# A change to a kernel

A Trainium2 kernel in raw Bass. Each change is traced through the code before it is run; then its result is given, and at the end why.

## The inputs

From the reference program:

~~~python
kernel_name = 'mk_vit_tower_postln_d1_tok_img1024_r4_bcb6dd'
~~~

The reference program's inputs, by name, type and shape:

~~~text
x: float32 [16, 3, 96, 96]
L0_tok_W: float32 [256, 768]
L0_tok_b: float32 [256]
L0_tok_cls_token: float32 [1, 1, 256]
L0_tok_pos_embedding: float32 [1, 37, 256]
L0_attn_ln1_g: float32 [256]
L0_attn_ln1_b: float32 [256]
L0_attn_ln2_g: float32 [256]
L0_attn_ln2_b: float32 [256]
L0_attn_q_U: float32 [256, 16, 48]
L0_attn_q_V: float32 [16, 48, 16]
L0_attn_q_b: float32 [16, 16]
L0_attn_k_U: float32 [256, 16, 48]
L0_attn_k_V: float32 [16, 48, 16]
L0_attn_k_b: float32 [16, 16]
L0_attn_v_U: float32 [256, 16, 48]
L0_attn_v_V: float32 [16, 48, 16]
L0_attn_v_b: float32 [16, 16]
L0_attn_out_U: float32 [256, 192]
L0_attn_out_V: float32 [192, 256]
L0_attn_out_b: float32 [256]
L0_attn_fc1_U: float32 [256, 128]
L0_attn_fc1_V: float32 [128, 1024]
L0_attn_fc1_b: float32 [1024]
L0_attn_fc2_U: float32 [1024, 128]
L0_attn_fc2_V: float32 [128, 256]
L0_attn_fc2_b: float32 [256]
L0_ffn_gate_w: float32 [15, 256]
L0_ffn_fc1_w: float32 [15, 512, 256]
L0_ffn_fc1_b: float32 [15, 512]
L0_ffn_geglu_mult: float32 [15, 256]
L0_ffn_fc2_w: float32 [15, 256, 256]
L0_ffn_fc2_b: float32 [15, 256]
L0_ffn_s_fc1_w: float32 [1024, 256]
L0_ffn_s_fc1_b: float32 [1024]
L0_ffn_s_geglu_mult: float32 [512]
L0_ffn_s_fc2_w: float32 [256, 512]
L0_ffn_s_fc2_b: float32 [256]
~~~

## The kernel

This version passes the check below. Parts that the changes do not touch are left out, as marked.

~~~python
from contextlib import ExitStack
import numpy as np
import concourse.bass as bass
from concourse import mybir
F32 = mybir.dt.float32
BF16 = mybir.dt.bfloat16
I32 = mybir.dt.int32
U32 = mybir.dt.uint32
ACT = mybir.ActivationFunctionType
ALU = mybir.AluOpType
AX = mybir.AxisListType
P = 128
B, CH, IMG, PATCH = 16, 3, 96, 16
NPATCH = (IMG // PATCH) ** 2
S = NPATCH + 1
# ... lines 16 to 20 left out
D = 256
DC = D // P
KP = CH * PATCH * PATCH // P
EC = 256 + B * NPATCH
# ... lines 25 to 34 left out
E, TOPK, F, FS = 15, 3, 256, 512
# ... lines 36 to 42 left out
GROUPS = (3, 3, 3, 3, 2, 2)
# ... lines 44 to 48 left out
TT = 5
# ... lines 50 to 57 left out
SUM_BANK = (6, 7, 5, 4, 3)
WARMS = 9
LOG_COLS = 20
NEWTON = 3
BIG = 3e38
TM = 64
PT = P // TM
NT = ((T * TOPK - E) // TM + E + PT - 1) // PT
NTT = NT * PT
# ... lines 67 to 73 stand in the diff
LESS_TO = (3, 6, 10, E)
MULT_POOL, MULT_MLP = 5, 7
EARLY = 8
_v = 0
def _col(n):
    global _v
    _v += n
    return _v - n
C_TOKB, C_POS, C_CLS = _col(DC), _col(DC * S), _col(DC)
C_LN1G, C_LN1B, C_LN2G, C_LN2B = _col(DC), _col(DC), _col(DC), _col(DC)
C_QB, C_KB, C_VB = _col(DC), _col(DC), _col(DC)
C_FC1B, C_RES = _col(FIC), _col(2 * DC)
NVEC = _v
_v = 0
C_ID, C_BLK, C_GRP, C_CAUS, C_ROWS, C_HEAD = _col(P), _col(HR), _col(DC * G3), _col(S), _col(RB * 4), _col(H)
NCST = _v
_v = 0
C_TRI, C_IOTA, C_TILE, C_128E, C_CA = _col(P), _col(P), _col(NTT), _col(E), _col(E)
# ... lines 92 to 97 stand in the diff
    ctx = ExitStack()
    with ctx:
        def sb(name, shape, dt=F32):
            return ctx.enter_context(nc.sbuf_tensor(name, shape, dt))
        def sem(name):
            return ctx.enter_context(nc.semaphore(name))
        emb_mem = sb("embed_sb", [P, KP * EC])
        emb = emb_mem[:, :].rearrange("p (k n) -> p k n", k=KP)
        tw_sb, pt_sb = emb[:, :, 0:D], emb[:, :, D:EC]
        pt_mem, tw_mem = emb_mem[:, 0:KP * B * NPATCH], emb_mem[:, KP * B * NPATCH:KP * EC]
# ... lines 108 to 156 left out
        nw_i = sb("nw_i", [P, QT], I32)
# ... lines 158 to 188 left out
        mult = sb("mult", [P, E * FC])
        rte = sb("rte", [P, NRTE])
        tri_bf = sb("tri_bf", [P, P], BF16)
        ones_bf = sb("ones_bf", [P, P], BF16)
        zrow = sb("zrow", [P, D])
        mask = sb("mask", [P, TT + 1, E], BF16)
        rank = sb("rank", [P, TT * E])
        over = sb("over", [P, 5, E])
        over_i = sb("over_i", [P, E], I32)
        slot = sb("slot", [P, TT * E])
# ... lines 199 to 205 stand in the diff
        owner_i = sb("owner_i", [P, NOVER], I32)
        tab = sb("tab", [P, 2, NT])
        gather_i = sb("gather_i", [P, NT], U32)
        dest_i = sb("dest_i", [P, NT], U32)
        stats = sb("stats", [P, TT, 6])
        moments = sb("moments", [P, TT, 2])
        dev = sb("dev", [P, 3, TT])
        hm = pt_mem[:, 0:FIC * HT].rearrange("p (f t) -> p f t", f=FIC)
        z1 = tw_mem[:, 0:T].rearrange("p (n t) -> p n t", n=NH)
        z2 = tw_mem[:, T:2 * T].rearrange("p (n t) -> p n t", n=NH)
        xg = pt_mem[:, 0:NXG * D].rearrange("p (i d) -> p i d", i=NXG)
        hot = pt_mem[:, NXG * D:NXG * D + TOPK * TT * P // 2].bitcast(BF16).rearrange("p (q s) -> p q s", q=TOPK * TT)
        hot_mem = tw_mem[:, 0:TOPK * TT * 4 * NT // 2].bitcast(BF16)
# ... lines 219 to 225 stand in the diff
        aT = cT_mem[:, 2 * D:4 * D].rearrange("p (a f s) -> p a f s", a=2, f=FC)
        gel_r = h1_mem[:, 0:2 * F].rearrange("p (a f) -> p a f", a=2)
        a_r = h1_mem[:, 2 * F:4 * F].rearrange("p (a f) -> p a f", a=2)
        rows_st = ln_mem[:, 0:TT * D].rearrange("p (t d) -> p t d", t=TT)
        ys = ln_mem[:, TT * D:(TT + NYS) * D].rearrange("p (i d) -> p i d", i=NYS)
        f2u_mem = f2u[:, :, :].rearrange("p f r -> p (f r)")
        h3_mem = h3[:, :, :].rearrange("p c t -> p (c t)")
        copy_w1 = [stage_mem[:, 0:W1C], stage_mem[:, WC:WC + W1C], pt_mem[:, NXG * D:NXG * D + W1C],
                   f1v[:, 0:W1C], xn_mem[:, 0:W1C], h0_mem[:, 0:W1C]]
        copy_w2 = [stage_mem[:, W1C:WC], stage_mem[:, WC + W1C:2 * WC], pt_mem[:, NXG * D + W1C:NXG * D + WC],
                   f2u_mem[:, 0:W2C], f2u_mem[:, W2C:2 * W2C], h3_mem[:, 0:W2C]]
        yr = wres[:, 0:TT * TOPK * D].rearrange("p (t k d) -> p t k d", t=TT, k=TOPK)
# ... lines 238 to 243 left out
        ps = ctx.enter_context(nc.psum_tensor("ps", [P, 8, 512], F32))
# ... lines 245 to 252 left out
        ld_xg = [sem(f"ld_xg{j}") for j in range(NXG)]
# ... lines 254 to 268 left out
        z2_mm, z2_done, mo_mm, mo_done = sem("z2_mm"), sem("z2_done"), sem("mo_mm"), sem("mo_done")
        lg_mm, gt, top_done = sem("lg_mm"), sem("gate_chain"), sem("top_done")
        gt_exp = sem("gate_exp")
        g_mm, x_mm, gel_done, t1_done = sem("g_mm"), sem("x_mm"), sem("gel_done"), sem("t1_done")
        y_mm, y_done = sem("y_mm"), sem("y_done")
        scaled, scaled_a = sem("scaled"), sem("scaled_act")
        ld_row = [sem(f"ld_row{j}") for j in range(ROWS_AHEAD)]
        less_done = sem("less_done")
        xr_mm, xr_out = sem("xr_mm"), sem("xr_out")
# ... lines 278 to 283 stand in the diff
        fin_mm, fin_st, fin, fin_sd, fin_rs, fin_out = (
            sem(n) for n in ("fin_mm", "fin_st", "fin", "fin_sd", "fin_rs", "fin_out"))
        class Norm:
            def __init__(self, name, *banks, steps):
                self.banks = banks
                self.sq = sem(name + "_sq")
                self.var, self.sd, self.rs = sem(name + "_var"), sem(name + "_sd"), sem(name + "_rs")
                self.bc = sem(name + "_bc")
                self.out = sem(name + "_out") if "out" in steps else None
# ... lines 293 to 297 left out
        VAR = 384
        def half(t, n):
            return t[:, :, n * HT:(n + 1) * HT]
        def mm(o, w, x, start=True, stop=True):
            return nc.tensor.matmul(o, w, x, start=start, stop=stop)
# ... lines 303 to 305 left out
        def keys_block(eng, p, par, u, c):
            return eng.tensor_tensor(
                kblk[:, par, u, c],
                kT[:, c, bass.ds(p * (2 * S) + u * S, S)].unsqueeze(1).to_broadcast([P, HR, S]),
                cst[:, C_BLK:C_BLK + HR].unsqueeze(2).to_broadcast([P, HR, S]), ALU.mult)
# ... lines 311 to 323 left out
        def less_first(pool, e):
# ... lines 325 to 327 left out
            for c in range(DC):
                nc.gpsimd.tensor_tensor(w1(e, c), w1(e, c), row, ALU.subtract).then_inc(less_done, 1)
# ... lines 330 to 336 left out
        def read_rows(eng, t):
            rows = P if t < TT - 1 else LAST
            at = NT * P + t * P * TOPK
            eng.dma_start(yr[0:rows, t], y_dram[at:at + rows * TOPK, :].rearrange("(r k) d -> r k d", k=TOPK)) \
# ... lines 341 to 344 left out
        def _(sp):
# ... lines 346 to 366 left out
            def load_row(e):
                if e >= ROWS_AHEAD:
                    sp.wait_ge(less_done, DC * (e - ROWS_AHEAD + 1))
                sp.dma_start(row_of(e), experts[e * P:e * P + 1, 0:2 * F].to_broadcast([P, 2 * F])) \
# ... lines 371 to 377 left out
            sp.dma_start(rte[:, :], rtes).then_inc(ld_rte, 16)
# ... lines 379 to 428 left out
        def _(pool):
# ... lines 430 to 434 left out
            def stage_values(p, par):
# ... lines 436 to 439 left out
                for c in range(DC):
                    for u in range(2):
                        pool.tensor_tensor(
                            vst[:, par, c, u].rearrange("p (r s) -> p r s", r=G3),
                            vT[:, c, bass.ds(p * (2 * S) + u * S, S)].unsqueeze(1).to_broadcast([P, G3, S]),
                            cst[:, C_GRP + c * G3:C_GRP + (c + 1) * G3].unsqueeze(2).to_broadcast([P, G3, S]),
# ... lines 446 to 448 left out
            for b in range(RB):
                nc.gpsimd.tensor_tensor(
                    vx[:, :, b], vr_sb[:, :, b].unsqueeze(2).to_broadcast([P, 3 * DC, 4, DH]),
                    cst[:, C_ROWS + 4 * b:C_ROWS + 4 * b + 4].unsqueeze(1).unsqueeze(3).to_broadcast([P, 3 * DC, 4, DH]),
# ... lines 453 to 480 left out
            def sums(n):
                pool.wait_ge(op_done, DC * (n + 1))
                pool.tensor_tensor(half(hs, n), xc[:, n], half(h1, n), ALU.add).then_inc(sum_done, 1)
# ... lines 484 to 494 left out
            pool.tensor_copy(tri_bf[:, :], rte[:, C_TRI:C_TRI + P]).then_inc(tri_done, 1)
# ... lines 496 to 507 left out
            def gather(i):
                if i >= NXG:
                    pool.wait_ge(xt_mm, i - NXG + 1)
                pool.indirect_dma_start(
                    out=xg[:, i % NXG], out_offset=None, in_=x_dram[:, :],
                    in_offset=bass.IndirectOffsetOnAxis(ap=gather_i[:, column(i):column(i) + 1], axis=0),
                ).then_inc(ld_xg[i % NXG], 16)
            def scatter(i):
                if i == 0:
                    pool.wait_ge(idx_done, 2)
                pool.wait_ge(ys_done, i + 1)
                pool.indirect_dma_start(
                    out=y_dram[:, :],
                    out_offset=bass.IndirectOffsetOnAxis(ap=dest_i[:, column(i):column(i) + 1], axis=0),
                    in_=ys[:, i % NYS], in_offset=None,
                ).then_inc(st_y[i % NYS], 16)
            pool.wait_ge(idx_done, 1)
            pool.wait_ge(st_x, 48)
            for i in range(NXG):
                gather(i)
            for i in range(NT):
                if i + NXG < NT:
                    gather(i + NXG)
# ... lines 531 to 535 left out
        def _(act):
# ... lines 537 to 540 left out
            def std(ln, n):
                act.wait_ge(ln.var, n + 1)
                nc.scalar.activation(sd[:, n], ps[:, ln.banks[n], VAR:VAR + QT], ACT.Sqrt,
# ... lines 544 to 663 left out
            def unit(k, u, e, n):
                j = u % 2
                act.wait_ge(g_mm, k + 1)
                if k >= 2:
                    act.wait_ge(t1_done, k - 1)
# ... lines 669 to 696 left out
            def diagonal(q):
                if q == 0:
                    act.wait_ge(idx_done, 2)
                    act.wait_ge(pick_done, 1)
                nc.scalar.activation(diag[:, q], ident, ACT.Copy, scale=picked[:, 1, q:q + 1]).then_inc(diag_done, 1)
            tile_in(0)
            tile_in(1)
            for j in range(0, NT, 2):
# ... lines 705 to 710 left out
                for q in range(max(j - 4, 0), min(max(j - 2, 0), TOPK * TT)):
# ... lines 712 to 729 left out
        def _(dve):
            nc.vector.memset(fill[:, :], 0.0).then_inc(init_done, 1)
            nc.vector.memset(eps_t[:, :], EPS).then_inc(init_done, 1)
            nc.vector.memset(spr[:, :], 0.0).then_inc(spread_done, 1)
            nc.vector.memset(ones_d, 1.0 / D).then_inc(spread_done, 1)
            dve.wait_ge(spread_done, 1)
            for q in range(NQ):
                nc.vector.memset(spr[SQ * q:SQ * q + 1, q * P:(q + 1) * P], 1.0).then_inc(spread_done, 1)
            nc.vector.memset(comb[:, :, :], 1.0).then_inc(init_done, 1)
            nc.vector.memset(lg[:, :, :], -BIG).then_inc(init_done, 1)
# ... lines 740 to 745 stand in the diff
            nc.vector.tensor_copy(caus_bf[:, :].rearrange("p (h s) -> p h s", h=HC),
                                  cst[:, C_CAUS:C_CAUS + S].unsqueeze(1).to_broadcast([P, HC, S])).then_inc(init_done, 1)
            for u in range(2):
                nc.vector.tensor_copy(v3[:, u, :, DH], cst[0:G3 * S, C_HEAD:C_HEAD + H]).then_inc(init_done, 1)
            dve.wait_ge(ld_vec, 16)
            pos = vec[:, C_POS:C_POS + DC * S].rearrange("p (c s) -> p c s", c=DC)
            for c in range(DC):
                hv = h0[:, c, :].rearrange("p (b s) -> p b s", b=B)
                nc.vector.tensor_scalar(hv[:, :, 0], pos[:, c, 0:1].to_broadcast([P, B]),
                                        vec[:, C_CLS + c:C_CLS + c + 1], None, ALU.add).then_inc(emb_done, 1)
            for n in range(NH):
                for c in range(DC):
                    dve.wait_ge(emb_mm, 2 * n + c + 1)
                    hv = h0[:, c, :].rearrange("p (b s) -> p b s", b=B)
                    nc.vector.scalar_tensor_tensor(
# ... lines 761 to 763 left out
                        pos[:, c, 1:S].unsqueeze(1).to_broadcast([P, HB, NPATCH]),
                        ALU.add, ALU.add).then_inc(emb_done, 1)
            def centre(n):
                dve.wait_ge(mean_mm, n + 1)
                nc.vector.tensor_tensor(
                    xc[:, n], half(h0, n),
                    ps[:, 6 + n, 0:HT].unsqueeze(1).to_broadcast([P, DC, HT]),
                    ALU.subtract).then_inc(centred_h0, 1)
            def centre_biases():
                dve.wait_ge(mean_mm, NH + 1)
                nc.vector.tensor_tensor(
                    res_b[:, :, :], vec[:, C_RES:C_RES + 2 * DC].rearrange("p (c v) -> p c v", c=DC),
                    ps[:, 3, 0:2].unsqueeze(1).to_broadcast([P, DC, 2]), ALU.subtract).then_inc(centred_h0, 1)
            def centre_weights():
                dve.wait_ge(ld_out, 32)
                nc.vector.tensor_reduce(w_sum[0:RO, 0:2], ov_sb[:, :, :], AX.X, ALU.add).then_inc(w_cen, 1)
                dve.wait_ge(ld_mlp, 96)
                nc.vector.tensor_reduce(w_sum[:, 2:3], f2v[:, :], AX.X, ALU.add).then_inc(w_cen, 1)
                dve.wait_ge(w_cen, 1)
                nc.vector.scalar_tensor_tensor(
                    ov_sb[:, :, :], w_sum[0:RO, 0:2].unsqueeze(2).to_broadcast([RO, 2, D]), -1.0 / D, ov_sb[:, :, :],
                    ALU.mult, ALU.add).then_inc(w_cen, 1)
                dve.wait_ge(w_cen, 2)
                nc.vector.scalar_tensor_tensor(
                    f2v[:, :], w_sum[:, 2:3].to_broadcast([P, D]), -1.0 / D, f2v[:, :],
                    ALU.mult, ALU.add).then_inc(w_cen, 1)
# ... lines 790 to 801 left out
            def inverse_root(ln, n):
                y, t = nw[:, 1], nw[:, 2]
                dve.wait_ge(ln.var, n + 1)
                var = ps[:, ln.banks[n], VAR:VAR + QT]
                step(nc.vector.tensor_scalar(t, var, EPS, None, ALU.add))
                step(nc.vector.tensor_scalar(nw_i[:, :], t.bitcast(I32), 1, None, ALU.arith_shift_right))
                nc.vector.tensor_scalar(nw[:, 0], t, -0.5, None, ALU.mult).then_inc(nw_done, 1)
                next(steps)
                step(nc.vector.tensor_scalar(y.bitcast(I32), nw_i[:, :], -1.0, float(0x5f3759df), ALU.mult, ALU.add))
                for k in range(NEWTON):
                    step(nc.vector.tensor_tensor(t, y, y, ALU.mult))
                    step(nc.vector.tensor_tensor(t, t, nw[:, 0], ALU.mult))
                    last = nc.vector.scalar_tensor_tensor(rs[:, n] if k == NEWTON - 1 else y, t, 1.5, y, ALU.add, ALU.mult)
# ... lines 815 to 836 left out
            def keys_out(n):
                for c in range(DC):
                    g = 6 * n + 2 + c
                    dve.wait_ge(pr_mm, g + 1)
                    nc.vector.tensor_scalar(kT[:, c, n * HT:(n + 1) * HT], ps[:, PROJ_BANK[g], 0:HT],
                                            vec[:, C_KB + c:C_KB + c + 1], None, ALU.add).then_inc(k_done, 1)
# ... lines 843 to 848 left out
            def centred(p, par):
# ... lines 850 to 852 left out
                nc.vector.tensor_tensor(
                    dsc[0:QROWS, par].rearrange("p (c h) s -> p c h s", c=DC), by_head(par),
                    mx[0:QROWS, par].rearrange("p (c h) -> p c h", c=DC).unsqueeze(3)
                    .to_broadcast([QROWS, DC, HC, S]), ALU.subtract).then_inc(s_cen, 1)
# ... lines 857 to 871 left out
            def attention_out(n, chunks=(0, 1)):
                for c in chunks:
                    dve.wait_ge(op_mm, 2 * n + c + 1)
                    nc.vector.scalar_tensor_tensor(
                        h1[:, c, n * HT:(n + 1) * HT], ps[:, OP_BANK[n] + c, 0:HT],
                        res_b[:, c, 0:1],
                        xc[:, n, c], ALU.add, ALU.add).then_inc(op_done, 1)
            def context(p):
# ... lines 880 to 885 left out
                nc.vector.tensor_tensor(
                    cx[0:QROWS], sums[:, :, 0:DH],
                    rsm[0:QROWS, par].unsqueeze(2).to_broadcast([QROWS, H, DH]), ALU.mult).then_inc(cx_done, 1)
# ... lines 889 to 904 left out
            def mlp_out(n):
                for c in range(DC):
                    dve.wait_ge(mo_mm, 2 * n + c + 1)
                    nc.vector.scalar_tensor_tensor(
                        hs[:, c, n * HT:(n + 1) * HT], ps[:, MO_BANK + c, 0:HT], res_b[:, c, 1:2],
                        hs[:, c, n * HT:(n + 1) * HT], ALU.add, ALU.add).then_inc(mo_done, 1)
            def z1_out(n):
                dve.wait_ge(z1_mm, n + 1)
                nc.vector.tensor_scalar(z1[:, n], ps[:, n, 0:HT], z_b[:, 0:1], None, ALU.add).then_inc(z1_done, 1)
# ... lines 914 to 939 left out
            def select():
# ... lines 941 to 947 left out
                nc.vector.memset(top[:, :, TOPK:8], BIG).then_inc(top_done, 1)
# ... lines 949 to 953 left out
                nc.vector.scalar_tensor_tensor(
                    mask[:, 0:TT], rep[:, :, 0:E], -BIG / 2,
                    rte[:, C_VALID:C_VALID + TT * E].rearrange("p (t e) -> p t e", t=TT),
                    ALU.is_lt, ALU.mult).then_inc(mask_done, 1)
            def order():
                dve.wait_ge(mask_done, 1)
                nc.vector.tensor_tensor_scan(rank[:, :], rte[:, C_RESET:C_RESET + TT * E], flat, 0.0,
                                             ALU.mult, ALU.add).then_inc(rt, 1)
            def softmax_start():
                link(nc.vector.tensor_tensor(lg[:, :, 0:E], lg[:, :, 0:E], top[:, :, 0:1].to_broadcast([P, TT, E]),
                                             ALU.subtract))
            def softmax_end():
                dve.wait_ge(gt_exp, 1)
                link(nc.vector.tensor_reduce(g1[:, :], lg[:, :, 0:E], AX.X, ALU.add))
# ... lines 968 to 970 left out
                link(nc.vector.tensor_tensor(lg[:, :, 0:E], lg[:, :, 0:E],
                                             g2[:, :].unsqueeze(2).to_broadcast([P, TT, E]), ALU.mult))
                dve.wait_ge(gt, 5)
                link(nc.vector.tensor_tensor(rep[:, :, 0:E], lg[:, :, 0:E], mask[:, 0:TT], ALU.mult))
            def weigh():
                dve.wait_ge(gt, 6)
                link(nc.vector.tensor_reduce(g1[:, :], rep[:, :, 0:E], AX.X, ALU.add))
                dve.wait_ge(gt, 7)
                link(nc.vector.tensor_scalar(g2[:, :], g1[:, :], 1e-20, None, ALU.add))
# ... lines 980 to 982 left out
                nc.vector.tensor_tensor(comb[:, :, NS:NE], rep[:, :, 0:E],
                                        g1[:, :].unsqueeze(2).to_broadcast([P, TT, E]), ALU.mult).then_inc(comb_done, 1)
# ... lines 985 to 987 left out
            def choose_weights():
                pick_of(1, comb[:, :, NS:NE])
                dve.wait_ge(rt, RT_END + TOPK)
                reduce_pick(1, pick_done)
            def pick_of(v, of):
                for q in range(TOPK):
                    nc.vector.scalar_tensor_tensor(
                        pick[:, v, q].rearrange("p (t e) -> p t e", t=TT),
                        rank[:, :].rearrange("p (t e) -> p t e", t=TT), q + 1.0, of,
                        ALU.is_equal, ALU.mult).then_inc(rt, 1)
            def reduce_pick(v, done):
                nc.vector.tensor_reduce(picked[:, v, :],
                                        pick[:, v, :, :].rearrange("p q (t e) -> p (q t) e", t=TT),
                                        AX.X, ALU.add).then_inc(done, 1)
            def slots():
                held, extra, upto, before, far = (over[:, i] for i in range(5))
                posn = ps[:, 3, 0:(TT + 1) * E]
                dve.wait_ge(pos_mm, 1)
                nc.vector.tensor_scalar(over_i[:, :], posn[:, TT * E:], float(TM - 1), None, ALU.add).then_inc(rt, 1)
                nc.vector.tensor_tensor(slot[:, :].rearrange("p (t e) -> p t e", t=TT),
                                        posn[:, 0:TT * E].rearrange("p (t e) -> p t e", t=TT),
                                        rte[:, C_128E:C_128E + E].unsqueeze(1).to_broadcast([P, TT, E]),
                                        ALU.add).then_inc(rt, 1)
                dve.wait_ge(rt, 3)
# ... lines 1012 to 1018 stand in the diff
                nc.vector.tensor_tensor(before, upto, extra, ALU.subtract).then_inc(rt, 1)
                dve.wait_ge(rt, 7)
                nc.vector.scalar_tensor_tensor(far, before, float(TM), rte[:, C_CA:C_CA + E],
                                               ALU.mult, ALU.add).then_inc(rt, 1)
                dve.wait_ge(rt, 8)
                nc.vector.scalar_tensor_tensor(
                    jump[:, :].rearrange("p (t e) -> p t e", t=TT),
                    posn[:, 0:TT * E].rearrange("p (t e) -> p t e", t=TT), TM - 0.5,
                    far.unsqueeze(1).to_broadcast([P, TT, E]), ALU.is_gt, ALU.mult).then_inc(rt, 1)
                dve.wait_ge(rt, 9)
                nc.vector.tensor_tensor(slot[:, :], slot[:, :], jump[:, :], ALU.add).then_inc(rt, 1)
                dve.wait_ge(rt, 10)
                nc.vector.tensor_tensor(jump[:, :], slot[:, :], flat, ALU.mult).then_inc(rt, 1)
            def choose():
                dve.wait_ge(rt, 11)
                pick_of(0, jump[:, :].rearrange("p (t e) -> p t e", t=TT))
# ... lines 1035 to 1062 stand in the diff
                    nc.vector.tensor_tensor(hot_val[:, :, v], hot_tile[:, :, :],
                                            rte[:, of:of + nq].unsqueeze(2).to_broadcast([P, nq, NT]),
                                            ALU.mult).then_inc(rt, 1)
            def places_hot(k):
                nc.vector.tensor_tensor(hot[:, k * TT:(k + 1) * TT],
                                        place[:, 1, k * TT:(k + 1) * TT].unsqueeze(2).to_broadcast([P, TT, P]),
                                        rte[:, C_IOTA:C_IOTA + P].unsqueeze(1).to_broadcast([P, TT, P]),
                                        ALU.is_equal).then_inc(hot_done, 1)
            def owners():
                upto = over[:, 2]
# ... lines 1073 to 1086 stand in the diff
                nc.vector.tensor_tensor(tab[:, 0], tabs[:, 0:NT], tab[:, 0], ALU.add).then_inc(tab_out, 1)
                dve.wait_ge(tab_out, 2)
                nc.vector.scalar_tensor_tensor(tab[:, 0], tab[:, 0], float(TOPK), tab[:, 1],
                                               ALU.mult, ALU.add).then_inc(tab_out, 1)
                dve.wait_ge(tab_out, 3)
                nc.vector.tensor_scalar(tab[:, 1], tab[:, 0], 0.5, float((NT - 1) * P), ALU.is_gt, ALU.mult).then_inc(tab_out, 1)
                dve.wait_ge(tab_out, 4)
                nc.vector.tensor_tensor(tab[:, 0], tab[:, 0], tab[:, 1], ALU.add).then_inc(tab_out, 1)
                dve.wait_ge(tab_out, 5)
                nc.vector.tensor_tensor(dest_i[:, :], tab[:, 0], rte[:, C_DUMP:C_DUMP + NT],
                                        ALU.max).then_inc(idx_done, 1)
            def routing(k):
                if k == 1:
                    select()
# ... lines 1101 to 1117 stand in the diff
                dve.wait_ge(x_mm, k + 1)
                dve.wait_ge(gel_done, k + 1)
                if k >= 4:
                    dve.wait_ge(y_mm, k - 3)
                nc.vector.scalar_tensor_tensor(
                    a_sh[:, u], ps[:, 5 + 2 * j, 0:HT], stage[:, e, WC + FC + j:WC + FC + j + 1], gel[:, j],
                    ALU.add, ALU.mult).then_inc(t1_done, 1)
                routing(k)
            shared_units(unit)
            def add_input(n):
                for c in range(DC):
                    dve.wait_ge(y_mm, 2 * FC * NS - 4 * (1 - n))
                    nc.vector.tensor_tensor(hs[:, c, n * HT:(n + 1) * HT], ps[:, 2 * n + c, 0:HT],
                                            h3[:, c, n * HT:(n + 1) * HT], ALU.add).then_inc(y_done, 1)
# ... lines 1132 to 1162 left out
            def last_scale(t):
# ... lines 1164 to 1170 left out
                else:
                    nc.vector.tensor_scalar(rows_st[0:rows, t], ps[0:rows, SUM_BANK[t], 0:D], moments[0:rows, t, 0:1],
                                            dev[0:rows, 1, t:t + 1], ALU.subtract, ALU.mult).then_inc(last_done, 1)
# ... lines 1174 to 1179 left out
        def _(pe):
            def keep_clock(bank, count):
                for _ in range(count):
                    mm(ps[:, bank, 0:HT], fill[:, 0:P], fill[:, :])
            def mean(n):
                for c in range(DC):
                    pe.wait_ge(emb_done, 2 * n + 3 + c)
                    last = mm(ps[:, 6 + n, 0:HT], ones_d, h0[:, c, n * HT:(n + 1) * HT], c == 0, c == DC - 1)
                last.then_inc(mean_mm, 1)
            def bias_means():
                for c in range(DC):
                    last = mm(ps[:, 3, 0:2], ones_d, vec[:, C_RES + 2 * c:C_RES + 2 * c + 2], c == 0, c == DC - 1)
                last.then_inc(mean_mm, 1)
            def var(ln, n):
                for c in range(DC):
                    pe.wait_ge(ln.sq, DC * n + c + 1)
                    for q in range(NQ):
                        last = mm(ps[SQ * q:SQ * (q + 1), ln.banks[n], VAR:VAR + QT], ones_d[:, 0:SQ],
                                  sq[:, n, c, q * QT:(q + 1) * QT], c == 0, c == DC - 1)
                last.then_inc(ln.var, 1)
            def spread(ln, n):
                pe.wait_ge(ln.rs, n + 1)
                for q in (0, 2, 1, 3):
                    rows, bank = slice(QB * (q // 2), QB * (q // 2 + 1)), ln.banks[n] + q // 2
                    last = mm(ps[:, bank, q % 2 * QT:(q % 2 + 1) * QT], spr[rows, q * P:(q + 1) * P], rs[rows, n])
                last.then_inc(ln.bc, 1)
            def compose(i):
# ... lines 1207 to 1209 left out
                for c in range(DC):
                    for k, (g, b) in enumerate(COMPOSE):
                        last = mm(ps[32 * g:32 * (g + 1), i, c * D:(c + 1) * D],
# ... lines 1213 to 1224 left out
            for k in range(KP):
                pe.wait_ge(ld_emb[k], 16)
                for n in range(NH):
                    for c in range(DC):
                        last = mm(ps[:, 2 * n + c, 0:HP], tw_sb[:, k, c * P:(c + 1) * P],
# ... lines 1230 to 1245 left out
            def projection(g):
# ... lines 1247 to 1256 left out
                for k in range(DC):
                    last = mm(ps[:, PROJ_BANK[g], 0:HT], wqkv[:, i, k, c * P:(c + 1) * P],
# ... lines 1259 to 1266 left out
            def scores(p, par):
                for u in range(2):
                    for r in range(2):
                        mm(ps[QB * u:QB * u + S, 2 * par + r, 0:DC * HR * S],
                           ident_bf[QB * r:QB * r + S, :], caus_bf[QB * r:QB * r + S, :], True, False)
                for c in range(DC):
                    for u in range(2):
                        for r in range(2):
                            rows = slice(QB * r, QB * (r + 1))
                            last = mm(ps[QB * u:QB * u + S, 2 * par + r, c * HR * S:(c + 1) * HR * S],
# ... lines 1277 to 1294 left out
            for c in range(DC):
                for k in range(2):
                    last = mm(ps[:, 3, c * D:(c + 1) * D], ou_sb[:, k, c * P:(c + 1) * P],
# ... lines 1298 to 1316 left out
            for c in range(DC):
                last = mm(ps[:, 7, 0:1], f1u[:, c], vec[:, C_LN2B + c:C_LN2B + c + 1], c == 0, c == DC - 1)
            last.then_inc(cmp_mm, 1)
            def output_projection(n, c):
                for k in range(DC):
                    last = mm(ps[:, OP_BANK[n] + c, 0:HT], wo[:, k, c * P:(c + 1) * P],
                              cT[:, k, n * HT:(n + 1) * HT], k == 0, k == DC - 1)
                last.then_inc(op_mm, 1)
            def context_products(p):
# ... lines 1326 to 1330 left out
                for g in range(NG):
                    h, hh = sum(GROUPS[:g]), GROUPS[g]
                    for u in range(2):
                        last = mm(ps[QB * u:QB * u + S, 7, h * DV:(h + hh) * DV],
# ... lines 1335 to 1374 left out
            def first_low(n):
                pe.wait_ge(f1u_done, DC)
                pe.wait_ge(ln2.out, DC * (n + 1))
                for k in range(DC):
                    last = mm(ps[:, n, 0:HT], f1u[:, k], sq[:, n, k], k == 0, k == DC - 1)
                last.then_inc(z1_mm, 1)
            def hidden(g):
# ... lines 1382 to 1385 left out
                mm(ps[:, HM_BANK + g % 2, 0:HT], f1v[:, f * P:(f + 1) * P], z1[:, n]).then_inc(hm_mm, 1)
            def second_low(g):
                n, f = g // FIC, g % FIC
                pe.wait_ge(hm_done, g + 1)
                ins = mm(ps[:, Z2_BANK + n, 0:HT], f2u[:, f], hm[:, f], f == 0, f == FIC - 1)
                if f == FIC - 1:
                    ins.then_inc(z2_mm, 1)
            def mlp_out(n):
# ... lines 1394 to 1397 left out
                for c in range(DC):
                    mm(ps[:, MO_BANK + c, 0:HT], f2v[:, c * P:(c + 1) * P], z2[:, n]).then_inc(mo_mm, 1)
# ... lines 1400 to 1425 left out
            def logits():
                pe.wait_ge(ln3.aff, NH * DC)
                for t in range(TT):
                    rows = P if t < TT - 1 else LAST
                    for k in range(DC):
                        last = mm(ps[0:rows, 3, 16 * t:16 * t + E], h3[:, k, t * P:t * P + rows], gw[:, k], k == 0, k == DC - 1)
# ... lines 1432 to 1439 left out
            def positions():
                pe.wait_ge(mask_done, 1)
                pe.wait_ge(tri_done, 1)
                o = ps[:, 3, 0:(TT + 1) * E].rearrange("p (t e) -> p t e", t=TT + 1)
                mm(o, tri_bf[:, :], mask[:, :, :], True, False)
                for t in range(TT):
                    last = mm(o[:, t + 1:], ones_bf[:, :], mask[:, t:t + 1].to_broadcast([P, TT - t, E]),
                              False, t == TT - 1)
                last.then_inc(pos_mm, 1)
            def slot_table():
                for q in range(TOPK * TT):
# ... lines 1451 to 1459 stand in the diff
                j = u % 2
                pe.wait_ge(t1_done, k + 1)
                if k % 4 == 0:
                    pe.wait_ge(scaled, FC * NS)
                for c in range(DC):
                    last = mm(ps[:, 2 * n + c, 0:HT], stage[:, e, W1C + j * D + c * P:W1C + j * D + (c + 1) * P],
                              a_sh[:, u], k % 4 == 0, k % 4 == 3)
                last.then_inc(y_mm, 1)
            def unit(k, u, e, n):
                j = u % 2
                if k % 2 == 0 and n == 0:
# ... lines 1471 to 1479 stand in the diff
                for which, done in ((1, g_mm), (0, x_mm)):
                    for c in range(DC):
                        col = c * 2 * F + which * F + j * P
                        if k in (0, 4) and which:
                            pe.wait_ge(ln3.aff, DC * n + c + 1)
                        last = mm(ps[:, 4 + 2 * j + (1 - which), 0:HT], stage[:, e, col:col + P],
                                  h3[:, c, n * HT:(n + 1) * HT], c == 0, c == DC - 1)
                    last.then_inc(done, 1)
                    if k == 0 and which:
                        mlp_out(1)
                    if k == 1 and which:
                        spread(ln3, 1)
                if k == 0:
                    var(ln3, 1)
                if k == 1:
                    logits()
                    rows_transposed(h3, 0, 2, xr_mm)
                if k in (2, 3):
                    pe.wait_ge(xr_out, k - 1)
                    rows_transposed(h3, k - 1, 2, xr_mm)
# ... lines 1500 to 1505 stand in the diff
            down(6, 2, 1, 1)
            down(7, 3, 1, 1)
            def tile_transposed(i):
                pe.wait_ge(ld_xg[i % NXG], 16 * (i // NXG + 1))
                if i >= 2:
                    pe.wait_ge(xt_done, i - 1)
                for c in range(DC):
                    last = nc.tensor.transpose(ps[:, 6 + i % 2, c * P:(c + 1) * P], xg[:, i % NXG, c * P:(c + 1) * P], ident)
# ... lines 1514 to 1518 left out
            def weights_1(i, c):
                yield slice(0, TM), w1(lower[i], c)
                yield slice(TM, P), w1(i, c) if i < E else copy_w1[i - E][:, c * 2 * F:(c + 1) * 2 * F]
            def weights_2(i, f):
                yield slice(0, TM), w2(lower[i], f)
                yield slice(TM, P), w2(i, f) if i < E else copy_w2[i - E][:, f * D:(f + 1) * D]
            def first(i):
# ... lines 1526 to 1533 left out
                if i == 0:
                    pe.wait_ge(idx_done, 1)
                for c in range(DC):
                    for rows, weights in weights_1(i, c):
                        last = mm(ps[rows, 4 + i % 2, :], xT[:, i % 2, c, rows], weights, c == 0, c == DC - 1)
# ... lines 1539 to 1548 left out
            def second(i):
# ... lines 1550 to 1552 left out
                for f in range(FC):
                    for rows, weights in weights_2(i, f):
                        last = mm(ps[rows, i % 2, 0:D], aT[:, i % 2, f, rows], weights, f == 0, f == FC - 1)
# ... lines 1556 to 1576 left out
            for t in range(TT):
                rows = P if t < TT - 1 else LAST
                o = ps[0:rows, SUM_BANK[t], 0:D]
                mm(o, comb17[:, t * P:t * P + rows], b2_sb[:, :], True, False)
                for c in range(DC):
                    mm(o[:, c * P:(c + 1) * P], hs[:, c, t * P:t * P + rows], ident, False, False)
            keep_clock(2, 8)
            pe.wait_ge(diag_done, TOPK * TT)
            for t in range(TT):
                rows = P if t < TT - 1 else LAST
                pe.wait_ge(ld_y[t], 16)
                for k in range(TOPK):
                    last = mm(ps[0:rows, SUM_BANK[t], 0:D], diag[0:rows, k * TT + t, 0:rows], yr[0:rows, t, k],
                              False, k == TOPK - 1)
                last.then_inc(fin_mm, 1)
def _features(a):
    a = np.asarray(a)
    a = np.moveaxis(a, -1, 0)
    a = a.reshape((a.shape[0] // P, P) + a.shape[1:])
    return np.ascontiguousarray(np.moveaxis(a, 0, 1))
def kernel(**inputs):
    import concourse.bacc as bacc
    from concourse.bass_utils import run_bass_kernel_spmd as run
    a = {k.replace("L0_", ""): np.asarray(v) for k, v in inputs.items()}
    f32 = np.float32
# ... lines 1602 to 1604 left out
    arrays["embed"] = np.concatenate([_features(a["tok_W"]), _features(x)], axis=2)
    heads = np.arange(H).reshape(2, DC, HR).transpose(1, 0, 2).reshape(H)
    cols = [_features(a["tok_b"]), _features(a["tok_pos_embedding"][0]), _features(a["tok_cls_token"][0, 0]),
# ... lines 1608 to 1611 left out
            np.stack([_features(a["attn_out_b"]), _features(a["attn_fc2_b"])], axis=2)]
    arrays["vecs"] = np.concatenate([c.reshape(P, -1) for c in cols], axis=1)
    p = np.arange(P)[:, None]
    place = np.concatenate([np.arange(g) for g in GROUPS])
    block = np.arange(RB)[None, :, None]
    rows = ((P * block + p[:, :, None]) // R == 2 * block + np.arange(4)).reshape(P, RB * 4)
    arrays["csts"] = np.concatenate([
        np.eye(P), (p // DH % HR == np.arange(HR)[None, :]),
        (place[np.arange(DC)[None, :] * HC + p // DH][:, :, None] == np.arange(G3)).reshape(P, DC * G3),
        np.where(np.arange(S)[None, :] > p % QB, -1e9, 0.0), rows, p // S == place[None, :]], axis=1).astype(f32)
    us, vs = [], []
    for w in "qkv":
        order = np.arange(H) if w == "v" else heads
        us.append(a[f"attn_{w}_U"][:, order].transpose(1, 2, 0).reshape(DC, RB, P, D).transpose(2, 0, 1, 3))
        vs.append(a[f"attn_{w}_V"][order].reshape(DC, RB, P, DH).transpose(2, 0, 1, 3))
    arrays["vrows"] = np.stack(vs, axis=1).reshape(P, -1)
    arrays["ut"] = np.stack(us, axis=1).reshape(P, 3, -1)
# ... lines 1629 to 1638 left out
    w1 = np.concatenate([sw1, a["ffn_fc1_w"]])
    w2 = np.concatenate([sw2, a["ffn_fc2_w"]])
    b1 = np.concatenate([sb1, a["ffn_fc1_b"]])
    mult = np.concatenate([a["ffn_s_geglu_mult"].reshape(NS, F), a["ffn_geglu_mult"]])
# ... lines 1643 to 1647 left out
    arrays["shared"] = np.stack([np.concatenate(
        weights(e) + [columns(b1[e][F:]), columns(b1[e][:F]), columns(mult[e])], axis=1) for e in range(NS)], axis=1)
    arrays["experts"] = np.concatenate([np.concatenate(weights(e), axis=1) for e in range(NS, NE)])
    arrays["mults"] = np.concatenate([columns(mult[e]) for e in range(NS, NE)], axis=1)
    arrays["bias1"] = b1[NS:]
    e_, q_ = np.arange(E), np.arange(TOPK * TT)
    token = (q_ % TT)[None, :] * P + p
    arrays["rtes"] = np.concatenate([
        p < np.arange(P)[None, :], np.tile(np.arange(P), (P, 1)), np.tile(np.arange(NTT), (P, 1)),
# ... lines 1657 to 1663 stand in the diff
    args = [nc.dram_tensor(k, v.shape, F32, kind="ExternalInput").ap() for k, v in arrays.items()]
    out = nc.dram_tensor("out", (T, D), F32, kind="ExternalOutput").ap()
    comb_dram = nc.dram_tensor("comb_dram", (NE, TPAD), F32, kind="Internal").ap()
    x_dram = nc.dram_tensor("x_dram", (T, D), F32, kind="Internal").ap()
    y_dram = nc.dram_tensor("y_dram", (YROWS, D), F32, kind="Internal").ap()
    vit_tower_kernel(nc, *args, out, comb_dram, x_dram, y_dram)
    r = run(nc, [arrays], core_ids=[0])
    return np.ascontiguousarray(r.results[0]["out"].reshape(B, S, D))
~~~

## The check

Each version is built for the chip and then run in the instruction-level simulator with its race detector on. The run must end, and the outputs must be finite and agree with the reference within bounds. A version can fail by a data race, a semaphore race, a deadlock, NaN or inf, wrong values, a read of memory that it has not written, or a refusal by the build. The simulator fills memory that was never written with NaN and refuses most reads of bytes that still belong to an earlier tile. The race detector takes semaphore waits and drains, with what follows from them, as order. Queue order serves between TensorE's matmuls and transposes, except in the row-tile case below; on another engine it does not order a compute instruction's write after an earlier compute instruction's read, whatever the distance. It also counts as data races, when nothing orders them, two engines on one PSUM bank and 32-partition quadrant, reads included; two matmuls from different row tiles of one tiling mode into one bank and quadrant; and two Pool instructions in which different Q7 cores both read or both write the same 16 partitions, the cores being counted from each operand's start partition. A wait on an engine's compute instruction covers its earlier compute instructions. Most reads of SBUF or PSUM bytes last written under another tensor's name are refused, padding included.

## Change 1, to the kernel above

~~~diff
--- before.py
+++ after.py
@@ -67,7 +67,7 @@
 YROWS = NT * P + TOPK * T
 NCOPY = NT - E
 NOVER = NTT - E
-RT_END = 28
+RT_END = 27
 NXG = 6
 NYS = 4
 ROWS_AHEAD = 4
@@ -92,6 +92,7 @@
 C_VALID, C_RESET, C_INV = _col(TT * E), _col(TT * E), _col(TOPK * TT)
 C_PLACE, C_FIRST = _col(1), _col(TOPK * TT)
 C_DST, C_DUMP = _col(TOPK * TT), _col(NT)
+C_TILE_TM = _col(NT)
 NRTE = _v
 def vit_tower_kernel(nc, embed, vecs, csts, vrows, ut, out_u, out_v, fc1_u, fc1_v, fc2_u, fc2_v,
                      gate, shared, experts, mults, bias1, rtes, b2, out, comb_dram, x_dram, y_dram):
@@ -199,7 +200,11 @@
         jump = sb("jump", [P, TT * E])
         pick = pair_mem[:, 0:2 * TOPK * TT * E].rearrange("p (v q n) -> p v q n", v=2, q=TOPK)
         picked = sb("picked", [P, 2, TOPK * TT])
-        pick_i = sb("pick_i", [P, 2, TOPK * TT], I32)
+        pick_i = sb("pick_i", [P, TOPK * TT], I32)
+        within_i = sb("within_i", [P, TOPK * TT], I32)
+        low_bits = sb("low_bits", [P, TOPK * TT], I32)
+        tm_t = sb("tm_t", [P, TOPK * TT])
+        start_t = sb("start_t", [P, TOPK * TT])
         place = sb("place", [P, 2, TOPK * TT])
         upper = sb("upper", [P, TOPK * TT])
         owner_f = sb("owner_f", [P, NOVER])
@@ -219,7 +224,8 @@
         hot_val = hot_mem[:, 0:TOPK * TT * 3 * NT].rearrange("p (q v i) -> p q v i", q=TOPK * TT, v=3)
         hot_tile = hot_mem[:, TOPK * TT * 3 * NT:].rearrange("p (q i) -> p q i", q=TOPK * TT)
         diag = emb_mem[:, NXG * D + WC:NXG * D + WC + TOPK * TT * P].rearrange("p (q s) -> p q s", q=TOPK * TT)
-        owner = pt_mem[:, 0:(NOVER) * E].rearrange("p (i e) -> p i e", e=E)
+        owner_at = NXG * D + TOPK * TT * P // 2
+        owner = pt_mem[:, owner_at:owner_at + NOVER * E].rearrange("p (i e) -> p i e", e=E)
         a_sh = xn_mem[:, 0:4 * HT].rearrange("p (u t) -> p u t", u=4)
         gel = h0_mem[:, 0:2 * HT].rearrange("p (j t) -> p j t", j=2)
         xT = cT_mem[:, 0:2 * D].rearrange("p (a c s) -> p a c s", a=2, c=DC)
@@ -278,6 +284,7 @@
         diag_done, last_done = sem("diag_done"), sem("last_done")
         mask_done, pos_mm, comb_done, rt, hot_done, pick_done = (
             sem(n) for n in ("mask_done", "pos_mm", "comb_done", "route", "hot_done", "pick_done"))
+        rt_init = sem("route_init")
         own_done, tab_mm, tab_out, idx_done = sem("own_done"), sem("tab_mm"), sem("tab_out"), sem("idx_done")
         xt_mm, xt_done, f1_mm, ge_done, a_done = (sem(n) for n in ("xt_mm", "xt_done", "f1_mm", "ge_done", "a_done"))
         at_mm, at_done, y2_mm, ys_done = sem("at_mm"), sem("at_done"), sem("y2_mm"), sem("ys_done")
@@ -740,6 +747,8 @@
             nc.vector.memset(mask[:, :, :], 0.0).then_inc(init_done, 1)
             nc.vector.memset(ones_bf[:, :], 1.0).then_inc(init_done, 1)
             nc.vector.memset(zrow[:, :], 0.0).then_inc(init_done, 1)
+            nc.vector.memset(low_bits[:, :], TM - 1).then_inc(rt_init, 1)
+            nc.vector.memset(tm_t[:, :], float(TM)).then_inc(rt_init, 1)
             dve.wait_ge(ld_cst, 16)
             for at in (0, QB):
                 nc.vector.tensor_copy(ident_bf[at:at + QB, :], cst[at:at + QB, C_ID + at:C_ID + at + S]).then_inc(init_done, 1)
@@ -1012,7 +1021,8 @@
                 nc.vector.tensor_scalar(over_i[:, :], over_i[:, :], TM.bit_length() - 1, None,
                                         ALU.arith_shift_right).then_inc(rt, 1)
                 dve.wait_ge(rt, 4)
-                nc.vector.tensor_scalar(extra, over_i[:, :], 1.0, 1.0, ALU.max, ALU.subtract).then_inc(rt, 1)
+                nc.vector.scalar_tensor_tensor(extra, over_i[:, :], 1.0, rte[:, C_VALID:C_VALID + E],
+                                               ALU.max, ALU.subtract).then_inc(rt, 1)
                 dve.wait_ge(rt, 5)
                 nc.vector.tensor_tensor_scan(upto, extra, zrow[:, 0:E], 0.0, ALU.add, ALU.add).then_inc(rt, 1)
                 dve.wait_ge(rt, 6)
@@ -1035,28 +1045,27 @@
                 dve.wait_ge(rt, 14)
                 reduce_pick(0, rt)
                 dve.wait_ge(rt, 15)
-                nc.vector.tensor_tensor(pick_i[:, 0], picked[:, 0], rte[:, C_INV:C_INV + TOPK * TT],
+                nc.vector.tensor_tensor(pick_i[:, :], picked[:, 0], rte[:, C_INV:C_INV + TOPK * TT],
                                         ALU.add).then_inc(rt, 1)
+                dve.wait_ge(rt_init, 2)
                 dve.wait_ge(rt, 16)
-                nc.vector.tensor_scalar(pick_i[:, 1], pick_i[:, 0], TM - 1, None, ALU.bitwise_and).then_inc(rt, 1)
+                nc.vector.tensor_tensor(within_i[:, :], pick_i[:, :], low_bits[:, :], ALU.bitwise_and).then_inc(rt, 1)
+                nc.vector.scalar_tensor_tensor(upper[:, :], pick_i[:, :], NT * TM - 0.5, tm_t[:, :],
+                                               ALU.is_ge, ALU.mult).then_inc(rt, 1)
                 dve.wait_ge(rt, 17)
-                nc.vector.tensor_scalar(pick_i[:, 0], pick_i[:, 0], TM.bit_length() - 1, None,
-                                        ALU.arith_shift_right).then_inc(rt, 1)
+                nc.vector.tensor_tensor(start_t[:, :], pick_i[:, :], within_i[:, :], ALU.subtract).then_inc(rt, 1)
                 dve.wait_ge(rt, 18)
-                nc.vector.tensor_copy(place[:, :, :], pick_i[:, :, :]).then_inc(rt, 1)
+                nc.vector.tensor_tensor(place[:, 1], within_i[:, :], upper[:, :], ALU.add).then_inc(rt, 1)
                 dve.wait_ge(rt, 19)
-                nc.vector.tensor_scalar(upper[:, :], place[:, 0], NT - 0.5, float(TM), ALU.is_ge, ALU.mult).then_inc(rt, 1)
-                dve.wait_ge(rt, 20)
-                nc.vector.tensor_tensor(place[:, 1], place[:, 1], upper[:, :], ALU.add).then_inc(rt, 1)
-                nc.vector.scalar_tensor_tensor(place[:, 0], upper[:, :], -NT / TM, place[:, 0],
+                nc.vector.scalar_tensor_tensor(place[:, 0], upper[:, :], -float(NT), start_t[:, :],
                                                ALU.mult, ALU.add).then_inc(rt, 1)
             nq = TOPK * TT
             def groups_hot():
+                dve.wait_ge(rt, 21)
+                nc.vector.tensor_tensor(hot_tile[:, :, :], place[:, 0].unsqueeze(2).to_broadcast([P, nq, NT]),
+                                        rte[:, C_TILE_TM:C_TILE_TM + NT].unsqueeze(1).to_broadcast([P, nq, NT]),
+                                        ALU.is_equal).then_inc(rt, 1)
                 dve.wait_ge(rt, 22)
-                nc.vector.tensor_tensor(hot_tile[:, :, :], place[:, 0].unsqueeze(2).to_broadcast([P, nq, NT]),
-                                        rte[:, C_TILE:C_TILE + NT].unsqueeze(1).to_broadcast([P, nq, NT]),
-                                        ALU.is_equal).then_inc(rt, 1)
-                dve.wait_ge(rt, 23)
                 nc.vector.tensor_scalar(hot_val[:, :, 0], hot_tile[:, :, :], rte[:, C_PLACE:C_PLACE + 1], None,
                                         ALU.mult).then_inc(rt, 1)
                 for v, of in ((1, C_FIRST), (2, C_DST)):
@@ -1073,14 +1082,14 @@
                 nc.vector.tensor_tensor(owner[:, :, :], upto.unsqueeze(1).to_broadcast([P, NOVER, E]),
                                         rte[:, C_TILE:C_TILE + NOVER].unsqueeze(2).to_broadcast([P, NOVER, E]),
                                         ALU.is_le).then_inc(rt, 1)
-                dve.wait_ge(rt, 27)
+                dve.wait_ge(rt, 26)
                 nc.vector.tensor_reduce(owner_f[:, :], owner[:, :, :], AX.X, ALU.add).then_inc(rt, 1)
                 dve.wait_ge(rt, RT_END)
                 nc.vector.tensor_scalar(owner_i[:, :], owner_f[:, :], E - 1.0, None,
                                         ALU.min).then_inc(own_done, 1)
             def tables():
                 dve.wait_ge(tab_mm, 1)
-                tabs = ps[:, 4, 0:3 * NT]
+                tabs = ps[:, 4, VAR:VAR + 3 * NT]
                 nc.vector.tensor_copy(tab[:, :, :].rearrange("p v i -> p (v i)"), tabs[:, NT:3 * NT]).then_inc(tab_out, 1)
                 dve.wait_ge(tab_out, 1)
                 nc.vector.tensor_tensor(gather_i[:, :], tabs[:, 0:NT], tab[:, 0], ALU.add).then_inc(idx_done, 1)
@@ -1101,17 +1110,16 @@
                 if k == 2:
                     order()
                     slots()
+                    choose()
                 if k == 3:
-                    choose()
+                    groups_hot()
                 if k == 4:
-                    groups_hot()
-                    places_hot(0)
+                    for q in range(TOPK):
+                        places_hot(q)
                 if k == 5:
-                    places_hot(1)
-                    places_hot(2)
+                    tables()
                 if k == 6:
                     owners()
-                    tables()
                     softmax_start()
             def unit(k, u, e, n):
                 j = u % 2
@@ -1451,9 +1459,8 @@
                     if q % TT == 0:
                         pe.wait_ge(hot_done, q // TT + 1)
                     if q == 0:
-                        pe.wait_ge(rt, 26)
-                        pe.wait_ge(t1_done, 7)
-                    last = mm(ps[:, 4, 0:3 * NT], hot[:, q],
+                        pe.wait_ge(rt, 25)
+                    last = mm(ps[:, 4, VAR:VAR + 3 * NT], hot[:, q],
                               hot_val[:, q].rearrange("p v i -> p (v i)"), q == 0, q == TOPK * TT - 1)
                 last.then_inc(tab_mm, 1)
             def down(k, u, e, n):
@@ -1471,9 +1478,7 @@
                     pe.wait_ge(ld_sh[e], 16)
                 if k == 1:
                     pe.wait_ge(hm_done, NH * FIC)
-                if k == 3:
-                    positions()
-                if k == 7:
+                if k == 6:
                     slot_table()
                 if k >= 2:
                     pe.wait_ge(t1_done, k - 1)
@@ -1500,6 +1505,8 @@
                 if k == 6:
                     pe.wait_ge(rt, 9)
                     pe.wait_ge(xr_out, 3)
+                if k == 2:
+                    positions()
                 if k >= 2:
                     down(k - 2, (u + 2) % 4, (k - 2) // FC % NS, (k - 2) // (NS * FC))
             shared_units(unit)
@@ -1657,7 +1664,7 @@
         np.tile(TM * (NOVER + e_), (P, 1)), np.tile(-TM * (NOVER + 1 + e_), (P, 1)),
         np.repeat(np.arange(TT)[None, :] * P + p < T, E, axis=1), np.tile(np.tile(e_ > 0, TT), (P, 1)),
         np.where(token < T, 0, 2 * NTT * TM), p, np.tile(P * (q_ % TT), (P, 1)),
-        np.tile(P + q_ // TT, (P, 1)), P * np.arange(NT)[None, :] + p], axis=1).astype(f32)
+        np.tile(P + q_ // TT, (P, 1)), P * np.arange(NT)[None, :] + p, np.tile(TM * np.arange(NT), (P, 1))], axis=1).astype(f32)
     arrays["b2"] = np.concatenate([a["ffn_s_fc2_b"][None], np.zeros((NS - 1, D), f32), a["ffn_fc2_b"]])
     arrays = {k: np.ascontiguousarray(v) for k, v in arrays.items()}
     nc = bacc.Bacc("TRN2", target_bir_lowering=False, num_devices=1)
~~~

### Trace

1. Diff in order.
- `RT_END` goes from 28 to 27.
- `C_TILE_TM` adds NT columns to `rte`.
- `pick_i` shrinks to [P,15]. `within_i`, `low_bits`, `tm_t` and `start_t` are new tensors.
- `owner` moves inside `pt_mem` to `owner_at`.
- Semaphore `rt_init` is new, with two early memsets.
- `extra` becomes a scalar_tensor_tensor against `C_VALID`.
- `choose` is rewritten. `groups_hot` compares with multiples of 64.
- The `owners` wait drops to 26.
- `tabs` moves within bank 4 to columns VAR onward.
- DVE routing: `choose` at k=2, `groups_hot` at 3, three `places_hot` at 4, `tables` at 5, `owners` at 6.
- PE `slot_table`: waits `rt` 25, drops `t1_done` 7, and runs at k=6 instead of 7. `positions` moves from the start of k=3 to late k=2.
- The host array gains a column group.

2. Sizes. T=592, TT=5 and TM=64. NT = (1761//64 + 15 + 1)//2 = 43//2 = 21, NTT=42, NOVER=27. HT=296 and VAR=384.

3. Do the `rt` counts agree?
- `order` gives 1. `slots` gives 2 and 3, then shift 4, `extra` 5, `upto` 6, `before` 7, `far` 8, `jump` 9, `slot` 10, `jump` 11.
- `choose`: picks 12 to 14, reduce 15, `pick_i` 16, `within_i` 17, `upper` 18, `start_t` 19, `place[:,1]` 20, `place[:,0]` 21.
- `start_t` waits 17, `place[:,1]` waits 18 and `place[:,0]` waits 19. Each covers its operands.
- `groups_hot` waits 21, then makes 22 and, after a wait on 22, 23, 24 and 25. PE waits 25.
- `owner` is 26, its reduce is 27, and `RT_END` is 27. `choose_weights` makes 28 to 30 and waits RT_END+3 = 30.
The renumbering is consistent.

4. Is the arithmetic the same?
- Slot 1350: within 1350&63 = 6, `start_t` 1344, `upper` 64. `place[:,0]` = 1344−21·64 = 0, matching tile 0, and `place[:,1]` = 70. The old form gave tile 21−21 = 0 and 70.
- Slot 130: within 2, start 128, `upper` 0, and it matches 64·2.
- An invalid token has 5376: start 5376, minus 1344 is 4032, above 64·20 = 1280, so there is no match.
- `C_VALID`'s first E columns are p<592, all 1, so `extra` equals the old max(.,1)−1.
- The bitwise operands are both int32, and `low_bits` is written before `rt_init` 2 is waited on.
These values hold.

5. Does the new `owner` overlap live data? `owner_at` = 1536 + 15·64 = 2496, and it ends at 2496+405 = 2901, inside the 3456 columns of `pt_mem`. `hot` ends at 2496 and `xg` ends at 1536, so gathers released by the earlier `idx_done` miss it. `copy_w1[2]` and `copy_w2[2]` cover 1536 to 3072 and so overlap it; their load waits are left out of the print, though their contents depend on `own_done`, which follows the reduce.

6. Is `groups_hot` at k=3 early for `hot_mem`, which covers `tw_mem` columns 0 to 630 and so `z1` and part of `z2`? PE issues `mlp_out(1)` after the first g product, and it waits `hm_done` for all hidden groups at k=1. DVE at k=3 has waited `x_mm` 4, which follows both on the PE queue. Closed by `dve.wait_ge(x_mm, k + 1)`.

7. Can `positions` at k=2 deadlock? It waits `mask_done` from `select`, which DVE reaches after `t1_done` 2. That needs `x_mm` 2 and `gel_done` 2, both from PE work already issued. `down(0)` now follows it, but DVE first waits `y_mm` at k=4. It writes bank 3, where the logits were consumed before the mask. `down(4)`, the next user of bank 3, comes behind `pe.wait_ge(rt, 9)`, which covers the last `posn` read. No cycle is seen in the printed lines.

8. Does `slot_table` at k=6 wait for ACT's last use of bank 4? g of k=4 is in bank 4+2·0 = 4. DVE's k=4 unit waits `gel_done` 5, and only then issues `places_hot(0)`, giving `hot_done` 1. PE waits that before q=0, so this side is ordered. Progress is also fine: `hot_done` 3 comes from DVE k=4 and needs `x_mm` 5, `gel_done` 5 and `y_mm` 1, while DVE's `tables` at k=5 waits for `tab_mm` 1.

9. What does PE write after `slot_table`? The printed lines are `if k == 6: slot_table()`, `if k >= 2: pe.wait_ge(t1_done, k - 1)`, then the `for which, done` loop. At k=6 that wait is `t1_done` 5, already met before `hot_done` 1. `down(6, 2, 1, 1)` shows u=2 for k=6, so j=0. The first product has which=1 and writes `ps[:, 4 + 2*j + (1 - which), 0:HT]`, which is bank 4, columns 0 to 295, all four quadrants. The `ln3.aff` wait is only for k 0 and 4.

10. What does DVE do meanwhile? `tables()` in `routing(5)` starts when `tab_mm` reaches 1. It reads `tabs = ps[:, 4, VAR:VAR + 3 * NT]`, columns 384 to 446 of bank 4, three times: the copy, `gather_i`, and the `tab[:, 0]` add after `tab_out` 1. PE has no wait on `tab_out` or `idx_done` before g of k=6. After `tab_mm`, both engines run on bank 4 and the same quadrants with nothing between them. Disjoint columns do not help: the Trainium skill's PSUM page says a collision is per bank and quadrant, whatever the address. ACT's gelu read of g(6) in bank 4 is likewise unordered against those DVE reads.

11. Did the old placement have the same exposure? No. It ran at k=7 behind `t1_done` 7, and unit 7's products go to banks 6 and 7, leaving bank 4 quiet. Moving the columns to VAR preserves the data from overwriting but not the bank from being shared.

12. Remaining: `C_TILE_TM` is appended last on host and device in matching order. SBUF growth is a few hundred bytes per partition, and the total cannot be formed.

13. Weighing. The arithmetic, counts and progress stand, with no deadlock found. The unordered pair in steps 9 and 10 exists on every schedule, since `tab_mm` releases DVE and the next PE instructions have no wait on DVE's reads. The forecast is a PSUM bank conflict on bank 4 between the k=6 gate matmuls and the `tabs` reads, reported as a data race.

Verdict before the run: it fails with a data race (chance of passing: 4 in 100).

### Result

The version failed with a data race.

~~~text
PsumBankConflict: PSUM bank conflict (core 0): DVE READ(ps) and the earlier PE WRITE(ps) both use PSUM bank 4, partitions 0-31, and nothing orders them: the earlier instruction is PE instruction #607 and engine DVE is only synchronized with PE instructions through #605.
Prior Instruction I-2577 :  PE Matmult out=[dt.float32@ps_set+2048:[[4096, 128], [1, 296]]] in=[dt.float32@h3_set+888:[[1184, 128], [1, 296]], dt.float32@stage_set+2310:[[3084, 128], [1, 128]]] start_tensor_calc=False stop_tensor_calc=True tile_size=(128, 128) tile_position=(0, 0)  update:S[g_mm]++1
Current Instruction I-1502 : DVE TensorCopy wait:S[tab_mm]>=1 out=[dt.float32@tab_set:[[42, 128], [1, 42]]] in=[dt.float32@ps_set+2453:[[4096, 128], [1, 42]]]  update:S[tab_out]++1
~~~

## Trying a fix

Steps 9 and 10 found this fault: PE #607 (`I-2577`, offset 2048 = bank 4) is the c=1 half of unit 6's gate product, and the DVE TensorCopy `I-1502` at 2453 = 2048+384+21 is the first `tabs` read. PE needs `tab_out` 2, covering all three reads; `idx_done` 1 would miss the last.

~~~diff
--- before.py
+++ after.py
@@ -1481,4 +1481,5 @@
                 if k == 6:
                     slot_table()
+                    pe.wait_ge(tab_out, 2)
                 if k >= 2:
                     pe.wait_ge(t1_done, k - 1)
~~~

`tab_out` 2 comes from the last `tabs` read, so unit 6's products, and the gelu read behind `g_mm`, follow every DVE access. No cycle shows: DVE reaches `tables` needing `x_mm` 6, `gel_done` 6, `y_mm` 2 and `tab_mm` 1, all from work ahead of the new wait. The third `tab_out` increment follows DVE's own wait on 2. Remaining risk is a hidden fault in left-out load waits around the moved `owner` or the later `own_done`. Chance of passing: 83 in 100.

The patched version passed the check.

The pass confirms that a PE wait on the last `tabs` read removes the conflict without a deadlock or wrong values in the simulator; the patched version was not run on a chip. It cures the fault and keeps `slot_table` at k=6. It gives up the overlap of unit 6's products, the one into bank 5 included, with those reads. Moving the table to another bank is a possible mend. A bank outside the unit products' 4 to 7 still needs its own check: `down(4)` writes banks 2 and 3 late in the same k=6.

## Why change 1 failed

The deciding rule is stated by the PSUM page of the Trainium skill: two engines on one bank and quadrant need an order, even on disjoint columns. Before the change, the table ran at k=7 behind `t1_done` 7, and unit 7's products went to banks 6 and 7. By the same page a chip would be harmed too when the accesses overlap: `PSUM_COLLISION`, and a colliding reader mostly gets wrong data. That is not run.

The trace in hindsight. The forecast was right. Steps 9 and 10 decided it: they name the k=6 gate product in bank 4, the three `tabs` reads and the missing wait. Recounted: NT=21, `rt` reaches `RT_END` = 27 at the `owner` reduce (and 30 after `choose_weights`), and `owner` spans 2496 to 2901 of 3456. The patched version's pass leaves the new `rt` counts, `positions` at k=2, `hot_mem` at k=3 and the moved `owner` without an objection in the simulator. Step 5 left the `copy_w1[2]` and `copy_w2[2]` load waits open because those lines are not printed. Step 10's extra claim about ACT's gelu read rests on left-out lines and has no message of its own; in the patched version unit 6's gate product, and so a read of it, comes after the `tabs` reads.

To carry over. When a PSUM result is moved earlier in a software-pipelined loop, list what every engine other than the reader then does in the same bank and quadrants, reads included, and find what orders each such access against the reader's, by a wait or by what follows from one. Separate columns in one bank do not replace that order.
